# A change to a kernel

A Trainium2 kernel in raw Bass. Each change is traced through the code before it is run; then its result is given, and at the end why.

## The kernel

This version passes the check below. Parts that the changes do not touch are left out, as marked.

~~~python
from contextlib import ExitStack
import concourse.bass as bass
from concourse import mybir
F32 = mybir.dt.float32
F32R = mybir.dt.float32r
F16 = mybir.dt.float16
BF16 = mybir.dt.bfloat16
U32 = mybir.dt.uint32
ALU = mybir.AluOpType
ACT = mybir.ActivationFunctionType
AX = mybir.AxisListType
P = 128
def gated_block(nc, x, ctx_1024, g_xattn, g_ffn, ln_gamma, ln_beta, w_q, w_kv, w_out, b_out, gate,
                gate_w, w1, w2, out):
    B, SQ, D = x.shape
    SK = ctx_1024.shape[1]
    INNER = w_q.shape[1]
    DH = 64
    H = INNER // DH
    PAIRS = H // 2
    QT = SQ // P
    KT = SK // P
    TT = B * QT
    E, _, F = w1.shape
    FT = F // P
    CAP = 160
    SLOTS = E * CAP
# ... lines 28 to 34 left out
    AHEAD = 2
    DROPPED = 4096.0
    ROW = 2 * D + 2
    R_X, R_ID, R_PROB = D, 2 * D, 2 * D + 1
    table = nc.dram_tensor("experts_table", (SLOTS, ROW), F32).ap()
    with ExitStack() as ctx:
        def sb(name, shape, dt):
            return ctx.enter_context(nc.sbuf_tensor(name, shape, dt))
        def pb(name, shape, dt=F32):
            return ctx.enter_context(nc.psum_tensor(name, shape, dt))
        def sem(name):
            return ctx.enter_context(nc.semaphore(name))
        ident = sb("ident", [P, P], F32)
# ... lines 48 to 50 left out
        tgates = sb("tgates", [P, 3], F32)
        gscale = sb("gscale", [P, 1], F32)
        w_hi = sb("w_hi", [P, 3 * INNER], F32R)
        w_lo = sb("w_lo", [P, 3 * INNER], F32R)
        wo = sb("wo", [P, PAIRS, D], F32)
        bo = sb("bo", [P, D], F32)
        X1 = sb("X1", [P, TT, D], F32)
# ... lines 58 to 61 left out
        VH = sb("VH", [P, KT, H, DH + 2], F16)
        VL = sb("VL", [P, KT, H, DH], F16)
        P32 = sb("P32", [P, 2, QT, 2 * SK], F32)
        PARTS = sb("PARTS", [P, 2, QT, 2, 2 * SK], F16)
        PT = sb("PT", [P, 2, QT, 2, 2, KT, P], F16)
# ... lines 67 to 71 left out
        O = sb("O", [P, QT, INNER], F32)
        OT = sb("OT", [P, QT * PAIRS, P], F32)
        stats = sb("stats", [P, TT, 6], F32)
        mv = sb("mv", [P, TT, 2], F32)
        vv = sb("vv", [P, TT], F32)
# ... lines 77 to 84 stand in the diff
        lexp = sb("lexp", [P, QT, E], F32)
        lsum = sb("lsum", [P, QT], F32)
        prob1 = sb("prob1", [P, QT], F32)
        cand = sb("cand", [P, QT, E], F32)
        winners = sb("winners", [P, QT, E], F32)
        iota_e = sb("iota_e", [P, QT, E], F32)
        hot_padded = sb("hot_padded", [P, QT + 3, E], BF16)
        hot = hot_padded[:, 2:2 + QT, :]
        tri = sb("tri", [P, P], BF16)
        ones_bf = sb("ones_bf", [P, P], BF16)
        taken = sb("taken", [P, E], F32)
        rank_hot = sb("rank_hot", [P, QT, E], F32)
        place3 = sb("place3", [P, QT, 3], F32)
        slot_now = sb("slot_now", [P, QT], U32)
        ids = sb("ids", [P, TT], F32)
        empty = sb("empty", [P, ST_TILES], F32)
        target = sb("target", [P, ST_TILES], U32)
        w1s = sb("w1s", [P, E, F], F32)
        xT_hi = sb("xT_hi", [P, 2, SQ], F32R)
        xT_lo = sb("xT_lo", [P, 2, SQ], F32R)
        XN = sb("XN", [P, QT, D], F32)
        XS = sb("XS", [P, SQ], F32)
        zeros = sb("zeros", [P, SLOTS // 2 // P * ROW], F32)
        w2s = sb("w2s", [P, E, FT, D], F32)
# ... lines 109 to 113 left out
        yT = VH[:].rearrange("p k h d -> p (k h d)").bitcast(F32)[:, 0:SLOTS]
        yrows = p32[:, 0:SLOTS].rearrange("p (t d) -> p t d", d=D)
        psAB = pb("psAB", [P, 1024])
        psCD = pb("psCD", [P, 1024])
        psEF = pb("psEF", [P, 1024])
        psO = pb("psO", [P, 512])
# ... lines 120 to 127 stand in the diff
        tgates_in = sem("tgates_in")
        wo_in = sem("wo_in")
        bo_in = sem("bo_in")
        bo_scaled = sem("bo_scaled")
        x_biased = sem("x_biased")
        ctx_in = sem("ctx_in")
        exp_w_in = sem("exp_w_in")
        w2_in = sem("w2_in")
# ... lines 136 to 139 left out
        stats_done = sem("stats_done")
        mv_done = sem("mv_done")
        vv_done = sem("vv_done")
        rstd_done = sem("rstd_done")
# ... lines 144 to 160 left out
        kq_lo_done = sem("kq_lo_done")
        max_done = sem("max_done")
        bias_done = sem("bias_done")
        score_psum = sem("score_psum")
        exp_done = sem("exp_done")
# ... lines 166 to 171 stand in the diff
        pv_done = sem("pv_done")
        rden_done = sem("rden_done")
        norm_done = sem("norm_done")
        ot_psum = sem("ot_psum")
        ot_done = sem("ot_done")
        proj_psum = sem("proj_psum")
        x1_done = sem("x1_done")
# ... lines 179 to 181 left out
        tok_done = sem("tok_done")
# ... lines 183 to 185 left out
        route = sem("route")
        lexp_done = sem("lexp_done")
        pos_psum = sem("pos_psum")
        slot_done = sem("slot_done")
        id_done = sem("id_done")
        hot_done = sem("hot_done")
        scattered = sem("scattered")
# ... lines 193 to 200 left out
        x1_out = sem("x1_out")
# ... lines 202 to 204 left out
        x_t = x.rearrange("b (t p) d -> p (b t) d", p=P)
        out_b = out.rearrange("b (t p) d -> b p t d", p=P)
# ... lines 207 to 211 left out
        def back(b, hp, k):
            return (b, hp - k) if hp >= k else (b - 1, hp - k + PAIRS)
        def is_last(b):
            return isinstance(b, int) and b == B - 1
        def is_first(b):
            return isinstance(b, int) and b == 0
# ... lines 218 to 220 left out
        def v_group(b, hp):
            if hp >= PAIRS - 2:
                return None if is_last(b) else (b + 1, 0, hp - PAIRS + 2)
            return (b, 0, hp + 2) if hp < 2 else (b, 1, hp - 2)
        OT_STEPS = {4: (0, 0), 6: (0, 1), 0: (1, 2), 2: (1, 3)}
        def ot_group(b, hp):
            if hp not in OT_STEPS or (is_first(b) and OT_STEPS[hp][0]):
                return None
# ... lines 229 to 234 stand in the diff
        def next_pair(b, hp, k):
            return (b, hp + k) if hp + k < PAIRS else (b + 1, hp + k - PAIRS)
        HALF = INNER // 2
        W_PARTS = [(c, half) for half in range(2) for c in (1, 0, 2)]
        def w_cols(part):
            c, half = W_PARTS[part]
# ... lines 241 to 244 left out
        def x_bank(b):
            return psEF[:, 768:768 + SQ] if b else psO
        def kq_bank(j):
            return psCD if j == 1 else psEF
        def score_bank(qt):
            return psCD if qt else psAB
        V_BANKS = [psX, psO]
# ... lines 252 to 257 stand in the diff
        FULL = float(E * CAP - 1)
        OUT_GROUPS = ST_TILES // 2
        ROWS_AFTER = [-(-2 * P * (i + 1) // CAP) - 1 for i in range(OUT_GROUPS)]
        ROWS_BEFORE = [-(-(e + 1) * CAP // (4 * P)) for e in range(E)]
# ... lines 262 to 264 left out
        def _(sp):
            def load_w(part):
# ... lines 267 to 269 left out
                sp.dma_start(wraw[:, w_cols(part)], src).then_inc(w_in[part], 16)
            sp.dma_start(X1[:, 0:QT, :], x_t[:, 0:QT, :]).then_inc(x_in, 16)
            sp.dma_start(ctx_raw[:], ctx_t[0]).then_inc(ctx_in, 16)
            load_w(0)
            load_w(1)
            sp.dma_start(norm_in[:, 0:1], ln_gamma.rearrange("(p o) -> p o", o=1)).then_inc(small_in, 16)
# ... lines 276 to 312 stand in the diff
            x1_store(B - 1)
            sp.wait_ge(scattered, 32 + 16 * TT)
            for i in range(3):
                tiles = slice(4 * i, min(4 * i + 4, ST_TILES))
                sp.dma_start(xe[:, tiles, :], table.rearrange("(t p) d -> p t d", p=P)[:, tiles, :]).then_inc(xe_in[i], 16)
            sp.wait_ge(x1_out, 16 * B)
            sp.wait_ge(out_done, 16 * ST_TILES)
        @block.gpsimd
        def _(pool):
# ... lines 322 to 328 left out
            def x_rstd(b):
                ts = slice(b * QT, b * QT + QT)
# ... lines 331 to 343 left out
            def xt_lo(b):
                pool.wait_ge(xt_hi_done, b + 1)
                pool.tensor_tensor(xT_lo[:, b % 2, :], XS[:], xT_hi[:, b % 2, :].bitcast(F32),
                                   ALU.subtract).then_inc(xt_lo_done, 1)
# ... lines 348 to 350 left out
            pool.wait_ge(row_consts, 1)
            pool.wait_ge(xn_done, QT)
# ... lines 353 to 358 stand in the diff
                      allow_small_or_imprecise_dtypes=True).then_inc(ident_zero, 1)
            pool.memset(hot_padded[:], 0.0).then_inc(pool_consts, 1)
            pool.memset(taken[:], FULL).then_inc(pool_consts, 1)
            pool.iota(ids[:], pattern=[[P, TT]], base=1, channel_multiplier=1,
                      allow_small_or_imprecise_dtypes=True).then_inc(ident_zero, 1)
            for part in range(3, 6):
                cs = w_cols(part)
                pool.wait_ge(w_hi_done, part + 1)
# ... lines 367 to 369 left out
            for i in range(2):
                half_rows = slice(i * SLOTS // 2, (i + 1) * SLOTS // 2)
                pool.dma_start(table[half_rows, :].rearrange("(p t) d -> p (t d)", p=P), zeros[:])\
                    .then_inc(scattered, 16)
            def token_rstd(b):
                if is_last(b):
                    pool.wait_ge(vv_done, b + 1)
                else:
                    pool.wait_ge(mv_done, b * QT + QT)
                    pool.tensor_scalar(vv[:, 0:QT], mv[:, 0:QT, 1], EPS, None, ALU.add).then_inc(vv_done, 1)
                    pool.wait_ge(vv_done, b + 1)
                pool.tensor_tensor(rstd[:, 0:QT], vv[:, 0:QT], mhalf[:, 0:QT], ALU.pow).then_inc(rstd_done, 1)
# ... lines 382 to 388 stand in the diff
                for t in range(QT):
                    pool.tensor_scalar(hot[:, t, :], iota_e[:, t, :], place3[:, t, 1:2], None, ALU.is_equal)\
                        .then_inc(hot_done, 1)
            def scatter(b):
# ... lines 393 to 403 stand in the diff
                    if hp == X_STATS_STEP + 1 and not is_last(b):
                        x_rstd(b + 1)
                    if hp == XN_STEP and not is_last(b):
                        xn(b + 1)
                    if hp == BIAS_STEP:
                        pool.wait_ge(bo_scaled, 1)
                        i = b * QT
                        pool.tensor_tensor(X1[:, i:i + QT, :], X1[:, i:i + QT, :],
                                           bo[:].unsqueeze(1).to_broadcast([P, QT, D]), ALU.add).then_inc(x_biased, 1)
                    if hp == PROJECT_STEP + 1 and not is_first(b):
                        token_rstd(b - 1)
                        tokens(b - 1)
                    if hp == X_STEP + 2 and not is_last(b):
# ... lines 417 to 435 stand in the diff
            for t in range(ST_TILES):
                pool.wait_ge(final_done, t + 1)
                pool.indirect_dma_start(out=out_rows, out_offset=bass.IndirectOffsetOnAxis(target[:, t:t + 1], 0),
                                        in_=yrows[:, t, :], in_offset=None, bounds_check=TT * P - 1,
                                        oob_is_err=False).then_inc(out_done, 16)
        @block.scalar
        def _(act):
# ... lines 443 to 446 left out
            def xt_hi(b):
# ... lines 448 to 450 left out
                act.activation(XS[:], x_bank(b)[:, 0:SQ], ACT.Identity, bias=norm_q[:, 1:2],
                               scale=norm_q[:, 0:1]).then_inc(xt_f32, 1)
# ... lines 453 to 457 left out
            def kq_hi(b, hp):
                j = b * PAIRS + hp
                act.wait_ge(kq_psum, j + 1)
                act.activation(HL[:, hp % 2, H_KHI:H_KHI + KQ], kq_bank(j)[:, 0:KQ], ACT.Copy).then_inc(kq_hi_done, 1)
            def v_hi(b, half, kt, bank=psV):
                n = b * 2 * KT + half * KT + kt
                act.wait_ge(v_psum, n + 1)
                act.activation(VH[:, kt, 8 * half:8 * half + 8, 0:DH],
                               bank[:].rearrange("p (h d) -> p h d", d=DH), ACT.Copy).then_inc(v_hi_done, 1)
            def tokt_copy(b, bank=psX):
# ... lines 468 to 475 stand in the diff
                    act.wait_ge(proj_psum, b)
                act.activation(OT[:, 4 * i:4 * i + 4, :], bank[:].rearrange("p (t c) -> p t c", c=P),
                               ACT.Copy).then_inc(ot_done, 1)
            def exps(b, hp, qt):
                j = b * PAIRS + hp
                par = hp % 2
                act.wait_ge(bias_done, 2 * j + qt + 1)
                if j >= 2:
                    act.wait_ge(plo_done, 2 * j - 4 + qt + 1)
                for h in range(2):
                    last = act.activation(P32[:, par, qt, SK * h:SK * h + SK], score_bank(qt)[:, SK * h:SK * h + SK],
                                          ACT.Exp, bias=NB[:, par, qt, h:h + 1])
                last.then_inc(exp_done, 1)
            def phi_second(b, hp):
                j = b * PAIRS + hp
                act.wait_ge(exp_done, 2 * j + 2)
                if j >= 2:
                    act.wait_ge(pt_in[1][hp % 2], transposed_value(j - 2))
                act.activation(PARTS[:, hp % 2, 1, 0], P32[:, hp % 2, 1], ACT.Copy).then_inc(phi_done[1], 1)
# ... lines 495 to 510 left out
            def batch(b):
                for j, hp in slots(b):
# ... lines 513 to 516 left out
                    if ot_group(b, hp):
                        ot_copy(*ot_group(b, hp))
                    if hp == CTX_STEP and not is_last(b):
                        ctxt_hi(b + 1)
                    if hp == TOKT_STEP and not is_first(b):
# ... lines 522 to 536 stand in the diff
                act.wait_ge(xet_psum, i + 1)
                act.activation(xeT[:, 512 * i:512 * i + n * P], FFN_BANKS[i % 2][:, 0:n * P], ACT.Copy).then_inc(xet_done, 1)
            rows_in(0)
            rows_in(1)
            for e in range(E):
# ... lines 542 to 550 left out
        def _(dve):
# ... lines 552 to 597 left out
            def phi_first(b, hp):
                j = b * PAIRS + hp
                dve.wait_ge(exp_done, 2 * j + 1)
                if j >= 2:
                    dve.wait_ge(pt_in[0][hp % 2], transposed_value(j - 2))
                dve.tensor_copy(PARTS[:, hp % 2, 0, 0], P32[:, hp % 2, 0]).then_inc(phi_done[0], 1)
            def normalise_heads(b, hp):
                j = b * PAIRS + hp
                sums = psO[:, 0:2 * QT * (DH + 1)].rearrange("p (g d) -> p g d", d=DH + 1)
                dve.wait_ge(pv_done, j + 1)
                dve.reciprocal(rden[:, hp % 2, :], sums[:, :, DH]).then_inc(rden_done, 1)
                dve.wait_ge(rden_done, j + 1)
                if hp % 2 == 0 and not is_first(b):
                    dve.wait_ge(ot_psum, b * 4 - 4 + hp // 2 + 1)
                o = O[:, :, P * hp:P * hp + P].rearrange("p q (h d) -> p h q d", h=2)
                dve.tensor_tensor(o, sums[:, :, 0:DH].rearrange("p (h q) d -> p h q d", h=2),
                                  rden[:, hp % 2, :].rearrange("p (h q) -> p h q", h=2).unsqueeze(3)
                                  .to_broadcast([P, 2, QT, DH]), ALU.mult).then_inc(norm_done, 1)
# ... lines 616 to 635 stand in the diff
                    dve.bn_aggr(mv[:, q, :], stats[:, q, :]).then_inc(mv_done, 1)
                dve.wait_ge(mv_done, b * QT + QT)
                if is_last(b):
                    dve.tensor_scalar(vv[:, 0:QT], mv[:, 0:QT, 1], EPS, None, ALU.add).then_inc(vv_done, 1)
# ... lines 640 to 646 stand in the diff
            def choose(b):
                n = b * ROUTE
                lg = ps_logits.rearrange("p (t e) -> p t e", e=E)
                dve.wait_ge(logit_psum, b + 1)
                dve.tensor_reduce(lmax[:], lg, AX.X, ALU.max).then_inc(route, 1)
                dve.wait_ge(route, n + 1)
                dve.tensor_tensor(cand[:], lg, wide(lmax[:]), ALU.subtract).then_inc(route, 1)
                for t in range(QT):
                    dve.scalar_tensor_tensor(out=winners[:, t, :], in0=lg[:, t, :], scalar=lmax[:, t:t + 1],
# ... lines 656 to 661 stand in the diff
                dve.wait_ge(pos_psum, b + 1)
                dve.tensor_tensor(rank_hot[:], ranks[:, 0:QT, :], hot, ALU.mult).then_inc(route, 1)
                dve.tensor_copy(taken[:], ranks[:, QT, :]).then_inc(route, 1)
                dve.wait_ge(lexp_done, b + 1)
                dve.tensor_reduce(lsum[:], lexp[:], AX.X, ALU.add).then_inc(route, 1)
                dve.wait_ge(route, n + 6)
                dve.tensor_reduce(place3[:, :, 0], rank_hot[:], AX.X, ALU.add).then_inc(route, 1)
                dve.wait_ge(route, n + 8)
                dve.reciprocal(prob1[:], lsum[:]).then_inc(route, 1)
                dve.wait_ge(route, n + 9)
                for t in range(QT):
                    dve.tensor_scalar(place3[:, t, 2:3], place3[:, t, 0:1], FULL + CAP, DROPPED, ALU.is_gt, ALU.mult)\
# ... lines 674 to 680 stand in the diff
                    dve.tensor_reduce(slot_now[:], place3[:], AX.X, ALU.add).then_inc(slot_done, 1)
            dve.wait_ge(x_in, 16)
            x_moments(0)
            xn(0)
            split_w(0)
            ctxt_lo(0)
# ... lines 687 to 694 left out
            def batch(b):
                for j, hp in slots(b):
                    row_max(b, hp, 0)
# ... lines 698 to 704 stand in the diff
                        normalise_heads(*back(b, hp, VALUES_BEHIND))
                    else:
                        if j >= VALUES_BEHIND:
# ... lines 708 to 723 stand in the diff
                        dve.tensor_tensor(gscale[:], tgates[:, 0:1], tgates[:, 1:2], ALU.mult).then_inc(gscale_done, 1)
                        dve.wait_ge(gscale_done, 1)
                        dve.wait_ge(bo_in, 16)
                        dve.tensor_scalar(bo[:], bo[:], gscale[:, 0:1], None, ALU.mult).then_inc(bo_scaled, 1)
# ... lines 728 to 739 stand in the diff
            dve.tensor_scalar(empty[:], xe[:, :, R_ID], 0.0, DROPPED, ALU.is_equal, ALU.mult).then_inc(target_done, 1)
            dve.wait_ge(target_done, 1)
            dve.scalar_tensor_tensor(out=target[:], in0=xe[:, :, R_ID], scalar=-1.0, in1=empty[:], op0=ALU.add,
                                     op1=ALU.add).then_inc(target_done, 1)
# ... lines 744 to 757 left out
        def _(pe):
# ... lines 759 to 764 left out
            def wait_x(free_when):
                if x_free[0]:
                    pe.wait_ge(*x_free[0])
                x_free[0] = free_when
# ... lines 769 to 806 left out
            def scores(b, hp, qt):
# ... lines 808 to 815 left out
                for k, q in ((H_KHI, H_QHI), (H_KLO, H_QHI), (H_KHI, H_QLO)):
                    for h in range(2):
                        rows = slice(64 * h, 64 * h + 64)
                        last = pe.matmul(score_bank(qt)[:, SK * h:SK * h + SK], hl[rows, q + P * qt:q + P * qt + P],
                                         hl[rows, k:k + SK], start=(q == H_QHI and k == H_KHI), stop=(q == H_QLO))
                last.then_inc(score_psum, 1)
            def values(b, hp):
                j = b * PAIRS + hp
                par = hp % 2
                if j:
                    pe.wait_ge(norm_done, j)
                else:
                    pe.wait_ge(row_consts, 1)
# ... lines 829 to 835 stand in the diff
                        for kt in range(KT):
                            phi, plo = PT[:, par, qt, 0, h, kt, :], PT[:, par, qt, 1, h, kt, :]
                            first_, last_ = kt == 0, kt == KT - 1
                            pe.matmul(psO[:, g:g + DH + 1], phi, VH[:, kt, head, 0:DH + 1], start=first_, stop=False)
                            pe.matmul(psO[:, g:g + DH], phi, VL[:, kt, head, :], start=False, stop=False)
                            last = pe.matmul(psO[:, g:g + DH + 1], plo, VH[:, kt, head, 0:DH + 1], start=False,
                                             stop=last_)
                last.then_inc(pv_done, 1)
            def o_transposes(b, i, bank=psX):
                if bank is psX:
                    wait_x((ot_done, b * 4 + i + 1))
                pe.wait_ge(norm_done, b * PAIRS + 2 * i + 2)
                for n in range(4):
                    pair, qt = divmod(4 * i + n, QT)
                    last = pe.transpose(bank[:, P * n:P * n + P], O[:, qt, P * pair:P * pair + P], ident[:])
                last.then_inc(ot_psum, 1)
# ... lines 852 to 873 stand in the diff
                else:
                    pe.wait_ge(pool_consts, 5)
                carried = taken[:].unsqueeze(1).to_broadcast([P, QT + 1, E])
                pe.matmul(ps_ranks.rearrange("p (t e) -> p t e", e=E), ident[:], carried, start=True, stop=False)
                for i, (counts, c) in enumerate(((tri, 2), (ones_bf, 1), (ones_bf, 0))):
                    last = pe.matmul(ps_ranks, counts[:], hot_padded[:, c:c + QT + 1, :].rearrange("p t e -> p (t e)"),
# ... lines 880 to 895 stand in the diff
                pe.wait_ge(wo_in, 16)
                for qt in range(QT):
                    dst = psX[:, D * qt:D * qt + D]
                    for pair in range(PAIRS):
                        last = pe.matmul(dst, OT[:, pair * QT + qt, :], wo[:, pair, :], start=(pair == 0),
                                         stop=(pair == PAIRS - 1))
                last.then_inc(proj_psum, 1)
            pe.wait_ge(ident_ready, 1)
            def x_transposes(b, behind=None):
# ... lines 905 to 908 left out
                for q in range(QT):
                    last = pe.transpose(x_bank(b)[:, P * q:P * q + P], XN[:, q, :], ident[:])
# ... lines 911 to 922 left out
            def batch(b):
                for j, hp in slots(b):
# ... lines 925 to 936 left out
                    if hp == CTX_STEP and not is_last(b):
                        ctx_transposes(b + 1)
                    if hp == TOKT_STEP and not is_first(b):
                        tok_transposes(b - 1)
                    if j >= VALUES_BEHIND:
# ... lines 942 to 967 stand in the diff
                if i == 2:
                    pe.wait_ge(xet_done, 1)
                for n in range(min(4, ST_TILES - 4 * i)):
                    last = pe.transpose(FFN_BANKS[i % 2][:, P * n:P * n + P], xe[:, 4 * i + n, 0:D], ident[:])
                last.then_inc(xet_psum, 1)
            def rows_out(i):
# ... lines 974 to 977 left out
                for n in range(2):
                    s = 2 * i + n
                    last = pe.transpose(FFN_BANKS[i % 2][:, P * n:P * n + P], yT[:, P * s:P * s + P], ident[:])
                last.then_inc(yrow_psum, 1)
            def up(e):
                for i in range(2):
                    if e:
                        pe.wait_ge(h_done, 2 * e - 1 + i)
                    for f in (2 * i, 2 * i + 1):
                        last = pe.matmul(psEF2[:, i, (f % 2) * CAP:(f % 2) * CAP + CAP], w1s[:, e, P * f:P * f + P],
# ... lines 988 to 1037 left out
~~~

## The check

Each version is built for the chip and then run in the instruction-level simulator with its race detector on. The run must end, and the outputs must be finite and agree with the reference within bounds. A version can fail by a data race, a semaphore race, a deadlock, NaN or inf, wrong values, a read of memory that it has not written, or a refusal by the build. The simulator fills memory that was never written with NaN and refuses most reads of bytes that still belong to an earlier tile. The race detector takes semaphore waits and drains, with what follows from them, as order. Queue order serves between TensorE's matmuls and transposes, except in the row-tile case below; on another engine it does not order a compute instruction's write after an earlier compute instruction's read, whatever the distance. It also counts as data races, when nothing orders them, two engines on one PSUM bank and 32-partition quadrant, reads included; two matmuls from different row tiles of one tiling mode into one bank and quadrant; and two Pool instructions in which different Q7 cores both read or both write the same 16 partitions, the cores being counted from each operand's start partition. A wait on an engine's compute instruction covers its earlier compute instructions. Most reads of SBUF or PSUM bytes last written under another tensor's name are refused, padding included.

## Change 1, to the kernel above

~~~diff
--- before.py
+++ after.py
@@ -77,8 +77,15 @@
         rstd = sb("rstd", [P, TT], F32)
         mhalf = sb("mhalf", [P, TT], F32)
         gw = sb("gw", [P, E], F32)
-        row = sb("row", [P, QT, ROW], F32)
-        tok, x_now = row[:, :, 0:D], row[:, :, R_X:R_X + D]
+        centre = sb("centre", [P, P], F32)
+        gw_mid = sb("gw_mid", [P, E], F32)
+        row2 = sb("row2", [P, 2, QT, ROW], F32)
+        def row_of(b):
+            return row2[:, b % 2]
+        def tok_of(b):
+            return row2[:, b % 2, :, 0:D]
+        def x_of(b):
+            return row2[:, b % 2, :, R_X:R_X + D]
         tT = sb("tT", [P, QT * P], F32)
         mark = sb("mark", [P, 1], F32)
         lmax = sb("lmax", [P, QT], F32)
@@ -120,8 +127,13 @@
         psX = pb("psX", [P, 512])
         ps_logits = psEF[:, 768:768 + QT * E]
         ps_ranks = psX[:, 0:(QT + 1) * E]
+        ps_gw_mid = psEF[:, 768:768 + E]
         x_in = sem("x_in")
         x_rest_in = sem("x_rest_in")
+        gw_in = sem("gw_in")
+        centre_done = sem("centre_done")
+        gw_mid_psum = sem("gw_mid_psum")
+        gw_mid_done = sem("gw_mid_done")
         small_in = sem("small_in")
         norm_scaled = sem("norm_scaled")
         w_in = [sem(f"w_in{i}") for i in range(6)]
@@ -166,6 +178,12 @@
         phi_done = [sem(f"phi{q}_done") for q in range(QT)]
         pt_in = [[sem(f"pt_in{q}{a}") for a in range(2)] for q in range(QT)]
         plo_done = sem("plo_done")
+        plo_dve_done = sem("plo_dve_done")
+        p_psum = sem("p_psum")
+        pthi_done = sem("pthi_done")
+        ptlo_done = sem("ptlo_done")
+        part_psum = sem("part_psum")
+        part_done = sem("part_done")
         v_psum = sem("v_psum")
         v_hi_done = sem("v_hi_done")
         v_lo_done = sem("v_lo_done")
@@ -229,6 +247,8 @@
             return (b - OT_STEPS[hp][0], OT_STEPS[hp][1])
         def transposed_value(j):
             return 16 * (j // 2 + 1)
+        LAST = B * PAIRS - 1
+        PIECE_FROM, PIECE_EVERY = PAIRS + 2, 3
         PROJECT_STEP = 3
         CTX_STEP = 1
         VALUES_BEHIND = 2
@@ -252,6 +272,7 @@
         psV = psEF[:, 0:512]
         FFN_BANKS = [psAB[:, 0:512], psCD[:, 0:512]]
         psEF2 = psEF[:].rearrange("p (i n) -> p i n", i=2)
+        X_LOAD_STEP, WO_STEP = 5, 3
         STORE_STEP, TOKT_STEP, LOGITS_STEP, RANKS_STEP = 4, 5, 6, 7
         BO_STEP, BIAS_STEP = 2, 3
         ROUTE = 14
@@ -276,37 +297,49 @@
             sp.dma_start(norm_in[:, 1:2], ln_beta.rearrange("(p o) -> p o", o=1)).then_inc(small_in, 16)
             for part in range(2, 6):
                 load_w(part)
-            sp.dma_start(X1[:, QT:TT, :], x_t[:, QT:TT, :]).then_inc(x_rest_in, 16)
             for i, g in enumerate((g_xattn, gate, g_ffn)):
                 sp.dma_start(gates[:, i:i + 1], g.rearrange("(o n) -> o n", o=1).to_broadcast([P, 1])).then_inc(tgates_in, 16)
             def x1_store(b):
                 sp.wait_ge(x1_done, B - 1 + QT if is_last(b) else b + 1)
-                sp.dma_start(out_b[b], x_now).then_inc(x1_out, 16)
+                sp.dma_start(out_b[b], x_of(b)).then_inc(x1_out, 16)
+            def x_load(b):
+                ts = slice(b * QT, b * QT + QT)
+                sp.dma_start(X1[:, ts, :], x_t[:, ts, :]).then_inc(x_rest_in, 16)
+            def expert_piece(i):
+                if i < E:
+                    sp.dma_start(w1s[:, i, :], w1[i]).then_inc(exp_w_in, 16)
+                else:
+                    sp.dma_start(w2s[:, i - E], w2[i - E].rearrange("(c p) d -> p c d", p=P)).then_inc(w2_in, 16)
             sp.dma_start(bo[:], b_out.rearrange("(o n) -> o n", o=1).to_broadcast([P, D])).then_inc(bo_in, 16)
-            sp.dma_start(wo[:], w_out.rearrange("(c p) n -> p c n", p=P)).then_inc(wo_in, 16)
-            sp.dma_start(gw[:], gate_w).then_inc(exp_w_in, 16)
+            sp.dma_start(gw[:], gate_w).then_inc(gw_in, 16)
+            x_load(1)
             sp.wait_ge(ctxt_psum, 1)
             sp.dma_start(ctx_raw[:], ctx_t[1]).then_inc(ctx_in, 16)
-            sp.dma_start(w1s[:, 0, :], w1[0]).then_inc(exp_w_in, 16)
             def transpose_parts(j, qt):
                 par = j % 2
-                sp.wait_ge(plo_done, 2 * j + qt + 1)
+                if j == LAST - 1 and qt == 1:
+                    sp.wait_ge(plo_dve_done, 1)
+                else:
+                    sp.wait_ge(plo_done, 2 * j + qt + 1)
                 if j >= 2 and qt == 0:
                     sp.wait_ge(pv_done, j - 1)
                 sp.dma_start_transpose(PT[:, par, qt].rearrange("p s h k n -> p (s h k) n"),
                                        PARTS[:, par, qt].rearrange("p s n -> p (s n)")).then_inc(pt_in[qt][par], 16)
             def batch(b):
                 for j, hp in slots(b):
-                    if hp == 0 and b == 1:
-                        for e in range(E):
-                            sp.dma_start(w2s[:, e], w2[e].rearrange("(c p) d -> p c d", p=P)).then_inc(w2_in, 16)
-                    if is_first(b) and hp:
-                        sp.dma_start(w1s[:, hp, :], w1[hp]).then_inc(exp_w_in, 16)
                     if hp == CTX_STEP + 1 and b + 2 < B:
                         sp.wait_ge(ctxt_psum, b + 2)
                         sp.dma_start(ctx_raw[:], ctx_t[b + 2]).then_inc(ctx_in, 16)
-                    for qt in range(QT):
-                        transpose_parts(j, qt)
+                    if j < LAST:
+                        for qt in range(QT):
+                            transpose_parts(j, qt)
+                    if is_first(b) and hp == WO_STEP:
+                        sp.dma_start(wo[:], w_out.rearrange("(c p) n -> p c n", p=P)).then_inc(wo_in, 16)
+                    if hp == X_LOAD_STEP and b + 2 < B:
+                        x_load(b + 2)
+                    piece, rest = divmod(j - PIECE_FROM, PIECE_EVERY)
+                    if rest == 0 and 0 <= piece < 2 * E:
+                        expert_piece(piece)
                     if hp == STORE_STEP and not is_first(b):
                         x1_store(b - 1)
             each_batch(batch)
@@ -353,6 +386,7 @@
             pool.memset(zeros[:], 0.0).then_inc(zeros_done, 1)
             pool.memset(ones_bf[:], 1.0).then_inc(ident_zero, 1)
             pool.wait_ge(ident_zero, 2)
+            pool.tensor_scalar(centre[:], ident[:], -1.0 / D, None, ALU.add).then_inc(centre_done, 1)
             pool.affine_select(out=tri[:], in_=ones_bf[:], compare_op=ALU.is_ge, fill=0.0, base=0,
                                pattern=[[1, P]], channel_multiplier=-1).then_inc(pool_consts, 1)
             pool.iota(iota_e[:], pattern=[[0, QT], [CAP, E]], base=-E * CAP, channel_multiplier=0,
@@ -382,7 +416,7 @@
             def tokens(b):
                 pool.wait_ge(rstd_done, b + 1)
                 for q in range(QT):
-                    pool.tensor_scalar(tok[:, q, :], x_now[:, q, :], mv[:, q, 0:1], rstd[:, q:q + 1], ALU.subtract,
+                    pool.tensor_scalar(tok_of(b)[:, q, :], x_of(b)[:, q, :], mv[:, q, 0:1], rstd[:, q:q + 1], ALU.subtract,
                                        ALU.mult).then_inc(tok_done, 1)
             def mark_first(b):
                 pool.wait_ge(route, b * ROUTE + 5)
@@ -393,11 +427,11 @@
                 pool.wait_ge(slot_done, b + 1)
                 pool.wait_ge(scattered, 32 + b * 16 * QT)
                 pool.wait_ge(x1_out, 16 * b + 16)
-                pool.tensor_copy(row[:, :, R_ID], ids[:, b * QT:b * QT + QT]).then_inc(id_done, 1)
+                pool.tensor_copy(row_of(b)[:, :, R_ID], ids[:, b * QT:b * QT + QT]).then_inc(id_done, 1)
                 pool.wait_ge(id_done, b + 1)
                 for t in range(QT):
                     pool.indirect_dma_start(out=table, out_offset=bass.IndirectOffsetOnAxis(slot_now[:, t:t + 1], 0),
-                                            in_=row[:, t, :], in_offset=None, bounds_check=SLOTS - 1,
+                                            in_=row_of(b)[:, t, :], in_offset=None, bounds_check=SLOTS - 1,
                                             oob_is_err=False).then_inc(scattered, 16)
             def batch(b):
                 for j, hp in slots(b):
@@ -417,19 +451,18 @@
                         xt_lo(b + 1)
                     if hp == 0 and b > 1:
                         scatter(b - 2)
-                    for qt in range(QT):
+                    for qt in range(QT if j < LAST - 1 else LAST - j):
                         par = hp % 2
                         pool.wait_ge(phi_done[qt], j + 1)
                         if j >= 2:
                             pool.wait_ge(pt_in[qt][par], transposed_value(j - 2))
                         pool.tensor_tensor(PARTS[:, par, qt, 1], P32[:, par, qt], PARTS[:, par, qt, 0],
                                            ALU.subtract).then_inc(plo_done, 1)
-                    if hp == LOGITS_STEP and not is_first(b):
+                    if hp == LOGITS_STEP and not is_first(b) and not is_last(b):
                         mark_first(b - 1)
             each_batch(batch)
             scatter(B - 2)
             token_rstd(B - 1)
-            mark_first(B - 1)
             scatter(B - 1)
             pool.wait_ge(x1_out, 16 * B)
             pool.wait_ge(target_done, 2)
@@ -468,8 +501,11 @@
                 act.wait_ge(tokt_psum, b + 1)
                 act.activation(tT[:], bank[:, 0:QT * P], ACT.Copy).then_inc(tokt_done, 1)
             def router_exp(b):
+                act.wait_ge(rstd_done, b + 1)
                 act.wait_ge(route, b * ROUTE + 2)
-                act.activation(lexp[:], cand[:], ACT.Exp).then_inc(lexp_done, 1)
+                for q in range(QT):
+                    last = act.activation(lexp[:, q, :], cand[:, q, :], ACT.Exp, scale=rstd[:, q:q + 1])
+                last.then_inc(lexp_done, 1)
             def ot_copy(b, i, bank=psX):
                 act.wait_ge(ot_psum, b * 4 + i + 1)
                 if i < 2 and not is_first(b):
@@ -522,15 +558,21 @@
                         tokt_copy(b - 1)
                     if v_group(b, hp):
                         v_hi(*v_group(b, hp))
-                    phi_second(b, hp)
+                    if j < LAST:
+                        phi_second(b, hp)
                     if hp == X_STEP and not is_last(b):
                         xt_hi(b + 1)
                     if hp == LOGITS_STEP and not is_first(b):
                         router_exp(b - 1)
             each_batch(batch)
+            for qt in range(QT):
+                act.wait_ge(p_psum, qt + 1)
+                act.wait_ge(pv_done, LAST - 1)
+                act.activation(PT[:, LAST % 2, qt, 0].rearrange("p h k n -> p (h k n)"), score_bank(qt)[:], ACT.Copy)\
+                   .then_inc(pthi_done, 1)
             ot_copy(B - 1, 2, psEF[:, 512:1024])
-            ot_copy(B - 1, 3, FFN_BANKS[0])
-            tokt_copy(B - 1, FFN_BANKS[1])
+            ot_copy(B - 1, 3, psEF[:, 512:1024])
+            tokt_copy(B - 1, FFN_BANKS[0])
             router_exp(B - 1)
             def rows_in(i):
                 n = min(4, ST_TILES - 4 * i)
@@ -616,20 +658,27 @@
             def add_attention(b, banks=None):
                 dve.wait_ge(proj_psum, b + 1)
                 dve.wait_ge(x_biased, b + 1)
-                dve.wait_ge(scattered, 32 + b * 16 * QT)
+                if b >= 2:
+                    dve.wait_ge(scattered, 32 + (b - 1) * 16 * QT)
                 if banks:
                     for q, bank in enumerate(banks):
-                        dve.scalar_tensor_tensor(out=x_now[:, q, :], in0=bank[:, 0:D], scalar=gscale[:, 0:1],
+                        dve.scalar_tensor_tensor(out=x_of(b)[:, q, :], in0=bank[:, 0:D], scalar=gscale[:, 0:1],
                                                  in1=X1[:, b * QT + q, :], op0=ALU.mult, op1=ALU.add).then_inc(x1_done, 1)
                     return
-                dve.scalar_tensor_tensor(out=x_now, in0=psX[:, 0:QT * D].rearrange("p (q d) -> p q d", q=QT),
+                dve.scalar_tensor_tensor(out=x_of(b), in0=psX[:, 0:QT * D].rearrange("p (q d) -> p q d", q=QT),
                                          scalar=gscale[:, 0:1], in1=X1[:, bass.ds(b * QT, QT), :], op0=ALU.mult,
                                          op1=ALU.add).then_inc(x1_done, 1)
+            def add_part(part, bank):
+                dve.wait_ge(part_psum, part + 1)
+                dve.wait_ge(x_biased, B)
+                dve.scalar_tensor_tensor(out=X1[:, TT - QT:TT, :], in0=bank[:, 0:QT * D].rearrange("p (q d) -> p q d", q=QT),
+                                         scalar=gscale[:, 0:1], in1=X1[:, TT - QT:TT, :], op0=ALU.mult,
+                                         op1=ALU.add).then_inc(part_done, 1)
             def token_moments(b):
                 dve.wait_ge(x1_done, B - 1 + QT if is_last(b) else b + 1)
                 dve.tensor_copy(mark[:], gscale[:])
                 for q in range(QT):
-                    dve.bn_stats(stats[:, q, :], x_now[:, q, :]).then_inc(stats_done, 1)
+                    dve.bn_stats(stats[:, q, :], x_of(b)[:, q, :]).then_inc(stats_done, 1)
                 dve.wait_ge(stats_done, b * QT + QT)
                 dve.tensor_copy(mark[:], gscale[:])
                 for q in range(QT):
@@ -640,7 +689,7 @@
             def tokens(b):
                 dve.wait_ge(rstd_done, b + 1)
                 for q in range(QT):
-                    dve.tensor_scalar(tok[:, q, :], x_now[:, q, :], mv[:, q, 0:1], rstd[:, q:q + 1], ALU.subtract,
+                    dve.tensor_scalar(tok_of(b)[:, q, :], x_of(b)[:, q, :], mv[:, q, 0:1], rstd[:, q:q + 1], ALU.subtract,
                                       ALU.mult).then_inc(tok_done, 1)
             def wide(a):
                 return a.unsqueeze(2).to_broadcast([P, QT, E])
@@ -656,6 +705,22 @@
                                              in1=iota_e[:, t, :], op0=ALU.is_equal, op1=ALU.mult).then_inc(route, 1)
                 dve.wait_ge(route, n + 4)
                 dve.tensor_reduce(place3[:, :, 1], winners[:], AX.X, ALU.min).then_inc(route, 1)
+            def mark_first(b):
+                dve.wait_ge(route, b * ROUTE + 5)
+                for t in range(QT):
+                    dve.tensor_scalar(hot[:, t, :], iota_e[:, t, :], place3[:, t, 1:2], None, ALU.is_equal)\
+                       .then_inc(hot_done, 1)
+            def low_parts():
+                par = (LAST - 1) % 2
+                dve.wait_ge(phi_done[1], LAST)
+                dve.wait_ge(pt_in[1][par], transposed_value(LAST - 3))
+                dve.tensor_tensor(PARTS[:, par, 1, 1], P32[:, par, 1], PARTS[:, par, 1, 0],
+                                  ALU.subtract).then_inc(plo_dve_done, 1)
+            def transposed_low(qt):
+                dve.wait_ge(pthi_done, qt + 1)
+                dve.tensor_tensor(PT[:, LAST % 2, qt, 1].rearrange("p h k n -> p (h k n)"), score_bank(qt)[:],
+                                  PT[:, LAST % 2, qt, 0].rearrange("p h k n -> p (h k n)"),
+                                  ALU.subtract).then_inc(ptlo_done, 1)
             def place(b):
                 n = b * ROUTE
                 ranks = ps_ranks.rearrange("p (t e) -> p t e", e=E)
@@ -674,7 +739,7 @@
                        .then_inc(route, 1)
                 dve.wait_ge(route, n + 10)
                 for t in range(QT):
-                    dve.tensor_scalar(row[:, t, R_PROB:R_PROB + 1], prob1[:, t:t + 1], tgates[:, 2:3], None, ALU.mult)\
+                    dve.tensor_scalar(row_of(b)[:, t, R_PROB:R_PROB + 1], prob1[:, t:t + 1], tgates[:, 2:3], None, ALU.mult)\
                        .then_inc(route, 1)
                 dve.wait_ge(route, n + 14)
                 with nc.allow_low_precision(reason="whole numbers below 8192"):
@@ -698,7 +763,15 @@
                     row_max(b, hp, 1)
                     if not (is_last(b) and hp + AHEAD >= PAIRS):
                         kq_lo(*next_pair(b, hp, AHEAD))
-                    if hp == PROJECT_STEP and not is_first(b):
+                    if j == LAST:
+                        low_parts()
+                        normalise_heads(*back(b, hp, VALUES_BEHIND))
+                        choose(b - 1)
+                        mark_first(b - 1)
+                    elif j == LAST - 1:
+                        phi_first(b, hp)
+                        normalise_heads(*back(b, hp, VALUES_BEHIND))
+                    elif hp == PROJECT_STEP and not is_first(b):
                         phi_first(b, hp)
                         add_attention(b - 1)
                         token_moments(b - 1)
@@ -708,16 +781,18 @@
                             normalise_heads(*back(b, hp, VALUES_BEHIND))
                         phi_first(b, hp)
                     if hp == X_STATS_STEP and not is_last(b):
-                        if is_first(b):
-                            dve.wait_ge(x_rest_in, 16)
+                        dve.wait_ge(x_rest_in, 16 * (b + 1))
                         x_moments(b + 1)
                     if hp == CTX_STEP and not is_last(b):
                         ctxt_lo(b + 1)
                     if v_group(b, hp):
                         v_lo(*v_group(b, hp))
-                    if hp == LOGITS_STEP and not is_first(b):
+                    if hp == LOGITS_STEP and is_first(b):
+                        dve.wait_ge(gw_mid_psum, 1)
+                        dve.tensor_copy(gw_mid[:], ps_gw_mid).then_inc(gw_mid_done, 1)
+                    if hp == LOGITS_STEP and not is_first(b) and not is_last(b):
                         choose(b - 1)
-                    if hp == RANKS_STEP and not is_first(b):
+                    if hp == RANKS_STEP and not is_first(b) and not is_last(b):
                         place(b - 1)
                     if is_first(b) and hp == BO_STEP:
                         dve.wait_ge(tgate_done, 1)
@@ -728,12 +803,18 @@
                         dve.wait_ge(ident_zero, 4)
                         dve.wait_ge(pool_consts, 5)
             each_batch(batch)
+            add_part(0, psX)
+            transposed_low(0)
+            transposed_low(1)
+            place(B - 2)
+            add_part(1, psEF)
             normalise_heads(B - 1, PAIRS - 2)
             normalise_heads(B - 1, PAIRS - 1)
             add_attention(B - 1, [psX, psEF[:, 0:512]])
             token_moments(B - 1)
+            choose(B - 1)
+            mark_first(B - 1)
             tokens(B - 1)
-            choose(B - 1)
             place(B - 1)
             for i in range(3):
                 dve.wait_ge(xe_in[i], 16)
@@ -829,7 +910,10 @@
                 if hp % 4 == 0:
                     pe.wait_ge(v_lo_done, b * 2 * KT + KT * (hp // 4 + 1))
                 for qt in range(QT):
-                    pe.wait_ge(pt_in[qt][par], transposed_value(j))
+                    if j == LAST:
+                        pe.wait_ge(ptlo_done, qt + 1)
+                    else:
+                        pe.wait_ge(pt_in[qt][par], transposed_value(j))
                     for h in range(2):
                         head = 2 * hp + h
                         g = (h * QT + qt) * (DH + 1)
@@ -852,22 +936,39 @@
             def tok_transposes(b, bank=psX):
                 if bank is psX:
                     wait_x((tokt_done, b + 1))
-                pe.wait_ge(tok_done, b * QT + QT)
+                pe.wait_ge(x1_done, B - 1 + QT if is_last(b) else b + 1)
                 for q in range(QT):
-                    last = pe.transpose(bank[:, P * q:P * q + P], tok[:, q, :], ident[:])
+                    last = pe.transpose(bank[:, P * q:P * q + P], x_of(b)[:, q, :], ident[:])
                 last.then_inc(tokt_psum, 1)
             def logits(b, behind=None):
                 if behind is not None:
                     pe.wait_ge(kq_lo_done, behind + 1)
                     ef_free.append((route, b * ROUTE + 4))
                 pe.wait_ge(tokt_done, b + 1)
-                pe.wait_ge(exp_w_in, 16 + 16 * E)
+                pe.wait_ge(gw_mid_done, 1)
                 for q in range(QT):
-                    last = pe.matmul(ps_logits[:, E * q:E * q + E], tT[:, P * q:P * q + P], gw[:], start=True, stop=True)
+                    last = pe.matmul(ps_logits[:, E * q:E * q + E], tT[:, P * q:P * q + P], gw_mid[:], start=True, stop=True)
                 last.then_inc(logit_psum, 1)
+            def router_weights(behind):
+                pe.wait_ge(kq_lo_done, behind + 1)
+                ef_free.append((gw_mid_done, 1))
+                pe.wait_ge(gw_in, 16)
+                pe.wait_ge(centre_done, 1)
+                pe.matmul(ps_gw_mid, centre[:], gw[:], start=True, stop=True).then_inc(gw_mid_psum, 1)
+            def last_transposes(qt):
+                pe.wait_ge(exp_done, 2 * LAST + qt + 1)
+                for n in range(2 * KT):
+                    last = pe.transpose(score_bank(qt)[:, P * n:P * n + P], P32[:, LAST % 2, qt, P * n:P * n + P], ident[:])
+                last.then_inc(p_psum, 1)
+            def project_part(part, bank, pairs):
+                pe.wait_ge(ot_done, (B - 1) * 4 + pairs[-1] // 2 + 1)
+                for qt in range(QT):
+                    for pair in pairs:
+                        last = pe.matmul(bank[:, D * qt:D * qt + D], OT[:, pair * QT + qt, :], wo[:, pair, :],
+                                         start=(pair == pairs[0]), stop=(pair == pairs[-1]))
+                last.then_inc(part_psum, 1)
             def ranks(b):
-                if not is_last(b):
-                    wait_x((route, b * ROUTE + 7))
+                wait_x((route, b * ROUTE + 7))
                 pe.wait_ge(hot_done, QT * (b + 1))
                 if b:
                     pe.wait_ge(route, (b - 1) * ROUTE + 7)
@@ -880,16 +981,13 @@
                                      start=False, stop=(i == 2))
                 last.then_inc(pos_psum, 1)
             def project_last(b, pairs):
-                if not pairs[0]:
-                    pe.wait_ge(*x_free[0])
-                pe.wait_ge(ot_done, b * 4 + (pairs[-1] + 1) // 2)
+                pe.wait_ge(ot_done, b * 4 + 4)
                 for qt in range(QT):
                     dst = [psX, psEF][qt][:, 0:D]
                     for pair in pairs:
-                        last = pe.matmul(dst, OT[:, pair * QT + qt, :], wo[:, pair, :], start=(pair == 0),
-                                         stop=(pair == PAIRS - 1))
-                if pairs[-1] == PAIRS - 1:
-                    last.then_inc(proj_psum, 1)
+                        last = pe.matmul(dst, OT[:, pair * QT + qt, :], wo[:, pair, :], start=(pair == pairs[0]),
+                                         stop=(pair == pairs[-1]))
+                last.then_inc(proj_psum, 1)
             def project(b):
                 wait_x((x1_done, b + 1))
                 pe.wait_ge(ot_done, b * 4 + 4)
@@ -942,26 +1040,37 @@
                         values(*back(b, hp, VALUES_BEHIND))
                     if v_group(b, hp):
                         v_project(*v_group(b, hp), behind=j + AHEAD)
-                    if hp == RANKS_STEP and not is_first(b):
+                    if hp == RANKS_STEP and not is_first(b) and not is_last(b):
                         ranks(b - 1)
                     if hp == X_STEP and not is_last(b):
                         x_transposes(b + 1, j + AHEAD)
+                    if hp == LOGITS_STEP and is_first(b):
+                        router_weights(j + AHEAD)
                     if hp == LOGITS_STEP and not is_first(b):
-                        logits(b - 1, min(j + AHEAD, B * PAIRS - 1))
+                        logits(b - 1, min(j + AHEAD, LAST))
                 if is_last(b):
-                    values(b, PAIRS - 2)
+                    wait_x((part_done, 1))
+                    project_part(0, psX, range(PAIRS // 2))
+                    last_transposes(0)
+                    last_transposes(1)
                     pe.wait_ge(kq_lo_done, B * PAIRS)
                     for free_when in ef_free:
                         pe.wait_ge(*free_when)
                     o_transposes(b, 2, psEF[:, 512:1024])
-                    project_last(b, range(PAIRS - 2))
+                    ranks(b - 1)
+                    project_part(1, psEF, range(PAIRS // 2, PAIRS - 2))
+                    values(b, PAIRS - 2)
                     values(b, PAIRS - 1)
-                    o_transposes(b, 3, FFN_BANKS[0])
+                    pe.wait_ge(ot_done, b * 4 + 3)
+                    o_transposes(b, 3, psEF[:, 512:1024])
+                    wait_x((x1_done, B - 1 + QT))
+                    pe.wait_ge(part_done, 2)
                     project_last(b, range(PAIRS - 2, PAIRS))
-                    tok_transposes(b, FFN_BANKS[1])
+                    tok_transposes(b, FFN_BANKS[0])
                     logits(b)
                     ranks(b)
             each_batch(batch)
+            pe.wait_ge(exp_w_in, 16 * E)
             pe.wait_ge(w2_in, 16 * E)
             def rows_in(i):
                 pe.wait_ge(xe_in[i], 16)
~~~

### Trace

1. The hunks, in order.
   - `row` becomes `row2[:, b % 2]`, and `centre` and `gw_mid` are added. New semaphores cover them and the last pair.
   - SP: X1 loads go per batch, expert weights go in pieces, `wo` moves, and the last pair gets no DMA transpose.
   - Pool: builds `centre`, skips the low parts of (LAST-1, qt 1) and of LAST, and drops `mark_first` for B-2 and B-1.
   - ACT: `router_exp` takes `scale=rstd`. ACT also writes the high half of PT for LAST.
   - DVE: `add_attention` waits for an older scatter. `add_part`, `low_parts`, `transposed_low` and a DVE `mark_first` are new, and the tail is reordered.
   - PE: x is transposed instead of tok, `gw_mid` is made, P is transposed for LAST, and the projection is split.

2. Sizes. `ROUTE = 14` with two-element loops gives QT=2. Four OT groups of 4 give PAIRS=8. The old `exp_w_in` total gives E=8, so SLOTS=1280 and ST_TILES=10. `psAB` holds 2*SK=1024, so SK=512 and KT=4. B is not printed.

3. Do all 16 expert pieces get issued? `divmod(j - 10, 3)` puts piece 15 at j=55, so B must be at least 7; with a smaller B `w2_in` would never reach 128. B stands in no printed line, so no fault is claimed. The spacing suits B=8 (j up to 63).

4. Router algebra. `centre` is ident minus 1/D, so `gw_mid` = centre.T @ gw removes the mean. Logits then lack only rstd, which is positive and leaves the argmax alone; `scale=rstd[:, q:q+1]` restores it in the exp. `centre` reads `ident` after `ident_zero` 2, a wait on a Pool instruction that covers the earlier Pool ones. `router_weights` writes psEF at 768 after `kq_lo_done`, and `ef_free.append((gw_mid_done, 1))` guards what follows.

5. X1 loads share `x_rest_in`. Can `x_load(2)` meet the wait for 16? It is issued after SP's `transpose_parts(5, ...)`, which needs DVE's `phi_first` at hp 5. The x pipeline must run stats, rstd, xn, `X_STEP`, `X_STEP + 2` by hp 7, so stats come before hp 5 and DVE has already passed its wait. No mixing.

6. The last pair. `last_transposes` waits for `exp_done` 2*LAST+qt+1 and fills eight 128-column blocks in h, kt order, matching PT. ACT overwrites PT after `pv_done` LAST-1, which is `values(LAST-2)`. DVE subtracts after `pthi_done`, and PE reads after `ptlo_done`. PSUM handoffs for psAB and psCD follow the same chain.

7. Low-part counts. At j=LAST-1 Pool does qt 0 only, bringing `plo_done` to 2*LAST-1. SP waits for exactly that, then for `plo_dve_done` 1 on qt 1. `exps(LAST)` asks for at most 2*LAST-2. All are reachable.

8. Does the tail deadlock? PE: `project_part(0)`, transposes, `o_transposes(2)`, `ranks(B-2)`, `project_part(1)`, values. DVE: `add_part(0)`, two `transposed_low`, `place(B-2)`, `add_part(1)`, normalise. `ranks` needs `part_done` 1, and `part_psum` 2 needs ACT's third OT copy. Each wait points backwards. `add_part(1)` re-reads X1 after `part_psum` 2, which follows PE's wait for `part_done` 1, so that same-engine read is ordered.

9. PE no longer waits for `tok_done`. What then orders Pool `tokens(b)`, reading `mv`, before DVE's next `bn_aggr`? Up to B-3, Pool's later `hot_done` leads through `pos_psum` to DVE. For B-2, Pool's later `plo_done` leads through SP, `pt_in`, `values` and `pv_done` into `normalise_heads`, before `token_moments(B-1)`. Ordered.

10. `hot` changes writer. DVE `mark_first(B-2)` follows `place(B-3)`, which waited `pos_psum` and `route` n+6. Increments of `hot_done` from Pool and DVE are therefore ordered.

11. `row2` reuse. `add_attention(b)` waits `32 + (b - 1) * 16 * QT`, so scatters through b-2 have landed. The buffer of parity b was last read by scatter(b-2), and that scatter itself waited for `x1_out`. Scatter(b-1) starts only after the same count, so the count is unambiguous.

12. The old wait, `32 + b * 16 * QT`, also covered scatter(b-1). Which other buffer leaned on it? `slot_now = sb("slot_now", [P, QT], U32)` is still single. Scatter(b-1) uses `IndirectOffsetOnAxis(slot_now[:, t:t + 1], 0)`, and `place(b)` then runs `dve.tensor_reduce(slot_now[:], place3[:], ...)`.

13. Run b=2. In batch 3, hp 0, Pool issues scatter(1), whose completion takes `scattered` from 64 to 96. At hp 3 `add_attention(2)` waits for only 64. At hp 7 `place(2)` waits on `pos_psum`, `lexp_done` and `route`; none of its printed lines waits on `scattered`. Pool's own next wait for 96 is in scatter(2), after `slot_done` 3, hence after the overwrite.

14. Is there an indirect order? Pool's `mark_first(2)` follows the scatter on its queue and reaches DVE by `hot_done` and `pos_psum`. That proves the DMA was issued, not finished. The Trainium skill's DMA page makes the full completion semaphore the ordering an author has. It also says Q7 cores generate the descriptors, so the indices may be consumed early on the Pool side; it does not say when an indirect DMA's offset read ends. At the end, scatter(B-2) and `place(B-1)` have only `rstd_done` between them, the same kind of edge.

15. Weighing. Routing algebra, PSUM handoffs, counts and the tail close on their lines. The open place is `slot_now`, whose protecting wait was weakened while only the row was doubled. If the offset read belongs to the DMA until completion, this is a data race, met first around `place(1)` against scatter(0). If it ends with Pool's issue, the version would pass. The forecast leans narrowly to the race.

Verdict before the run: it fails with a data race (chance of passing: 47 in 100).

### Result

The version failed with a data race.

~~~text
RaceCondition: Single-core race (core 0)
WRITE(slot_now) without proper synchronization with prior op READ(slot_now) that updates scattered to 48, but this WRITE only waited on scattered >= 32.
Prior Instruction I-607 :  PL DMACopy out=[dt.float32@experts_table_set:[[258, 1280], [1, 258]]] in=[dt.float32@row2_set:[[1032, 128], [1, 258]], dt.uint32@slot_now_set:[[2, 128], [1, 1]], R[Pool_val_1279_605]] queue=qPoolDynamic mode=Copy oob_is_err=False cce_op=AluOpType.bypass single_packet=False ant_dge_precooked=False  update:S[scattered]+=16
Current Instruction I-2935 : DVE TensorReduce wait:S[route]>=28 out=[dt.uint32@slot_now_set:[[2, 128], [1, 2]]] in=[dt.float32@place3_set:[[6, 128], [3, 2], [1, 3]]] op=AluOpType.add axis=AxisListType.X  update:S[slot_done]++1
~~~

## Trying a fix

Step 12 found it, step 15 the place: `place(1)`, at `route` 28, overwrites `slot_now` with `scattered` known only to 32, while scatter(0)'s first DMA ends at 48. `place` can wait itself. The weakened wait also ordered `x1_store(B - 1)` behind scatter(B-2)'s `x1_out` wait; the patch adds an order there too.

~~~diff
--- before.py
+++ after.py
@@ -302,4 +302,6 @@
             def x1_store(b):
                 sp.wait_ge(x1_done, B - 1 + QT if is_last(b) else b + 1)
+                if not is_first(b):
+                    sp.wait_ge(x1_out, 16 * b)
                 sp.dma_start(out_b[b], x_of(b)).then_inc(x1_out, 16)
             def x_load(b):
@@ -743,4 +745,5 @@
                        .then_inc(route, 1)
                 dve.wait_ge(route, n + 14)
+                dve.wait_ge(scattered, 32 + b * 16 * QT)
                 with nc.allow_low_precision(reason="whole numbers below 8192"):
                     dve.tensor_reduce(slot_now[:], place3[:], AX.X, ALU.add).then_inc(slot_done, 1)
~~~

Before writing `slot_now`, `place(b)` now waits for every scatter through b-1. Pool issues those without needing `place(b)`, so no cycle appears, and scatter(b) raises `scattered` only after `slot_done` b+1. The stores on `x1_out` now complete one after another, so scatter(B-2) cannot count the last store's increments. `row2` stays doubled. The remaining risk is a tail fault that the first error hid, resting partly on left-out lines; passing is the likelier outcome. Chance of passing: 80 in 100.

The patched version passed the check.

The run confirms a patched version without reported races in the simulator; it was not run on a chip. The wait in `place` cures the `slot_now` race, but the write of `slot_now` in `place(B - 1)` can no longer overlap scatter(B-2). The `x1_out` hunk was never run alone and no message named `x1_out`, so no result shown here proves a need for it. Without it, nothing in the printed lines orders the increments of `x1_store(B - 1)` after the wait for `16 * b + 16` in scatter(B-2). The added wait in SP orders them directly after the increments that the scatter's wait counts. For the earlier stores it only adds order, because SP has by then waited for a `plo_done` that Pool raises after the scatter's wait.

## Why change 1 failed

The rule, from the message, is that an indirect DMA's read of its offset tensor lasts until the DMA's increment. The Trainium skill's DMA page likewise makes the full completion count the ordering an author has.

Before the change, `add_attention(1)` waited for `32 + b * 16 * QT` = 64, which protected the single `slot_now` as well.

Whether a chip would be harmed is unclear: Q7 cores generate the descriptors, and when they finish reading the offsets is not shown here.

The trace in hindsight. The verdict before the run was right, for the right cause. Steps 12 and 13 decided it and hold, and step 15 named the reported pair. Step 15 says that the counts and the tail close on their lines, but the steps did not trace the `x1_out` count of scatter(B-2).

Step 14 left open when the offset read ends. The message settles that for the checker.

Recounted: 64 to 96 for scatter(1), the wait of 64 in `add_attention(2)`, `plo_done` at 2*LAST-1, and piece 15 at j=55.

The patched version ends, so B is at least 7, which closes step 3. It keeps the order of the tail that step 8 traced, with the two added waits. Step 4's order after `ident` and step 5's place of the statistics rest on lines left out.

To carry over. When a wait is relaxed because one buffer was doubled, list every other buffer and every semaphore count that the old wait guarded. Count the offset tensor of an indirect DMA as read until its completion semaphore.
